# A change to a kernel

A Trainium2 kernel in raw Bass. Each change is traced through the code before it is run; then its result is given, and at the end why.

## The inputs

From the reference program:

~~~python
kernel_name = 'mk_xattn_ffn_d1_seqx_r2_7ed6f2'
~~~

The reference program's inputs, by name, type and shape:

~~~text
x: float32 [16, 224, 512]
ctx_1024: float32 [16, 750, 512]
L0_xattn_Wq: float32 [512, 512]
L0_xattn_Wk: float32 [512, 512]
L0_xattn_Wv: float32 [512, 512]
L0_xattn_Wo: float32 [512, 512]
L0_ffn_W_sw: float32 [512, 8]
L0_ffn_b_sw: float32 [8]
L0_ffn_W1: float32 [8, 512, 2048]
L0_ffn_b1: float32 [8, 2048]
L0_ffn_W2: float32 [8, 2048, 512]
L0_ffn_b2: float32 [8, 512]
~~~

## The kernel

This version passes the check below. Parts that the changes do not touch are left out, as marked.

~~~python
from contextlib import ExitStack
import concourse.bass as bass
from concourse import mybir
ALU = mybir.AluOpType
ACT = mybir.ActivationFunctionType
AX_X = mybir.AxisListType.X
F32 = mybir.dt.float32
F32R = mybir.dt.float32r
BF16 = mybir.dt.bfloat16
I32 = mybir.dt.int32
U32 = mybir.dt.uint32
P = 128
EPS = 1e-5
STRETCH = 2.0 ** 0.5 / 1.41421
NOWHERE = 65536.0
C_ID, C_LOW, C_ONE, C_BASE, C_RANK, C_TOK, C_END = 0, 128, 240, 352, 368, 384, 386
def wait_alone(eng, sem, count, settled):
    if not isinstance(count, int):
        count = eng.compute_val(count)
        eng.wait_ge(settled, 1)
    eng.wait_ge(sem, count)
def later(eng, sem, count):
    if not (isinstance(count, int) and count <= 0):
        eng.wait_ge(sem, count)
MID_LINKS = 30
class Links:
    def __init__(self, eng, sem):
        self.eng, self.sem, self.base, self.n = eng, sem, 0, 0
    def __call__(self, instruction):
        instruction.then_inc(self.sem, 1)
        self.n += 1
    def count(self):
        return self.base + self.n
    def done(self):
        self.eng.wait_ge(self.sem, self.count())
class Shapes:
    def __init__(self, x, ctx_t, w1, w2):
        self.B, self.L, self.D = x.shape
        self.S = ctx_t.shape[3]
        self.H, self.HD = 16, 32
        self.E, self.CH = w1.shape[0], w1.shape[1]
# ... lines 42 to 44 left out
        self.CAP = self.T // self.E
        self.TP = 112
        self.NT = self.L // self.TP
        self.KC = self.D // P
        self.SP = 125
        self.NS = self.S // self.SP
        self.G = self.H // 4
        self.HALF = self.S // 2
def whole(nc, sh, x, ctx_t, wk_t, wv_t, wq_t, wo_t, w_sw, b_sw, w1, w2, b1, b2, consts, table, xrows, loads, out):
    B, L, D, S, KC, G, NS, TP, NT = sh.B, sh.L, sh.D, sh.S, sh.KC, sh.G, sh.NS, sh.TP, sh.NT
    SP, HALF, HD, E, CAP, T = sh.SP, sh.HALF, sh.HD, sh.E, sh.CAP, sh.T
    NI = G * NS
    SCALE = float(HD) ** -0.5
    KQ = 12 * 16
    PV, PB = 3, 5
    CH, FC = sh.CH, sh.FC
    NST = CAP // TP
    NF = FC // P
    FT = CH * NF
    with ExitStack() as ctx:
        def sb(name, shape, dt=F32):
            return ctx.enter_context(nc.sbuf_tensor(name, shape, dt))
        def sem(name):
            return ctx.enter_context(nc.semaphore(name))
        ps_s = ctx.enter_context(nc.psum_tensor("ps_scores", [P, 2, 2, 512], F32))
        ps_h = ctx.enter_context(nc.psum_tensor("ps_four", [P, 4, 512], F32))
        ps_o, ps_a, ps_b, ps_c = (ps_h[:, n, :] for n in range(4))
        ps_y = ps_s[:].rearrange("p a b n -> p (a b) n")
# ... lines 73 to 76 left out
        low16 = sb("low16", [TP, TP], BF16)
# ... lines 78 to 102 left out
        hot = sb("hot", [TP, NT, E])
        hot16 = sb("hot16", [TP, NT, E], BF16)
        sgp = sb("sgp", [TP, NT, E])
        sgn = sb("sgn", [TP, NT, E])
# ... lines 107 to 113 left out
        blank = sb("blank", [P, T // P], I32)
        b1_sb = sb("b1_sb", [P, E, FT])
        b1s = sb("b1s", [P, E, FT])
        gelu_first = sb("gelu_first", [TP, NT])
        tok = sb("tok", [TP, NST], I32)
        tok_next = sb("tok_next", [TP, NST], I32)
        def over(stack, name, shape, dt=F32):
            return stack.enter_context(nc.sbuf_tensor(name, shape, dt))
        def gap(stack, name, size):
            over(stack, name, [P, size])
        with ExitStack() as past:
            w_hl = {n: over(past, f"w{n}_hl", [P, 2, KC, D], F32R) for n in "qvk"}
            w_hl["o"] = wo_hl
            ctx_hl = over(past, "ctx_hl", [P, 2, KC, S], F32R)
            v_sb = over(past, "v_sb", [P, NS, D])
            kq_hl = over(past, "kq_hl", [P, 2, 2, 4 * L], F32R)
            q_st = over(past, "q_st", [P, 4, G, L], F32R)
            k_st = over(past, "k_st", [P, 2, 4, S], F32R)
            probs = over(past, "probs", [P, PB, 4, L])
        w1_raw = over(ctx, "w1_raw", [P, 4, KC, FC])
        w2_raw = over(ctx, "w2_raw", [P, 4, NF, D])
        w1_hl = over(ctx, "w1_hl", [P, 2, 2, KC, FC], F32R)
        w2_hl = over(ctx, "w2_hl", [P, 2, 2, NF, D], F32R)
        y_side = over(ctx, "y_side", [P, KC, CAP])
        gap(ctx, "gap_ctx", 2 * KC * S - 4 * NF * D - KC * CAP)
        xs_in = over(ctx, "xs_in", [TP, NST, D])
        hid = over(ctx, "hid", [P, 2, CAP])
        gap(ctx, "gap_v", NS * D - NST * D - 2 * CAP)
        hid_hl = over(ctx, "hid_hl", [P, 4, 2, CAP], F32R)
        xs_hl = over(ctx, "xs_hl", [P, 2, KC, CAP], F32R)
        res = over(ctx, "res", [TP, NST, D])
        res_b = over(ctx, "res_b", [TP, NST, D])
        b2_sb = over(ctx, "b2_sb", [TP, 1, D])
        gap(ctx, "gap_k", 8 * S - (2 * NST + 1) * D)
        y_sb = over(ctx, "y_sb", [TP, NST, D])
        cst_in, router_in = sem("cst_in"), sem("router_in")
        w_in = [sem(f"w_in{i}") for i in range(10)]
        raw_in = [sem(f"raw_in{k}") for k in range(4)]
        x_in_s = sem("x_in_s")
        xres_in = sem("xres_in")
        kst_in = [sem("kst_in0"), sem("kst_in1")]
        qst_in = sem("qst_in")
        xrows_kept, out_kept, numbered = sem("xrows_kept"), sem("out_kept"), sem("numbered")
        k_proj, v_proj, q_proj = sem("k_proj"), sem("v_proj"), sem("q_proj")
        xn_turned, wo_out, x2_turned = sem("xn_turned"), sem("wo_out"), sem("x2_turned")
        logits_out, pos_out = sem("logits_out"), sem("pos_out")
        scores_out, pv_out = sem("scores_out"), sem("pv_out")
        w_hi, w_lo = sem("w_hi"), sem("w_lo")
        ctx_hi, ctx_lo, first_hi = sem("ctx_hi"), sem("ctx_lo"), sem("first_hi")
        k_hi, k_lo, q_hi, q_lo = sem("k_hi"), sem("k_lo"), sem("q_hi"), sem("q_lo")
        xnt_hi, xnt_lo, o_hi, o_lo = sem("xnt_hi"), sem("xnt_lo"), sem("o_hi"), sem("o_lo")
# ... lines 165 to 169 left out
        counts_read = sem("counts_read")
        blank_set = sem("blank_set")
        var1_ready, var2_ready = sem("var1_ready"), sem("var2_ready")
        rstd1_ready, rstd2_ready = sem("rstd1_ready"), sem("rstd2_ready")
        xn_ready, x2_ready, xn2_ready = sem("xn_ready"), sem("x2_ready"), sem("xn2_ready")
        z_ready, hot_ready, rows_ready = sem("z_ready"), sem("hot_ready"), sem("rows_ready")
        rows_scaled, placed = sem("rows_scaled"), sem("placed")
        dve_link, pool_link = sem("dve_link"), sem("pool_link")
        xs_in_s, res_in, b2_in = sem("xs_in_s"), sem("res_in"), sem("b2_in")
        tok_in, tok_kept, blanked = sem("tok_in"), sem("tok_kept"), sem("blanked")
        b1_in = sem("b1_in")
        w1_in = [sem(f"w1_in{i}") for i in range(4)]
        w2_in = [sem(f"w2_in{i}") for i in range(4)]
        stored = sem("stored")
        b1_scaled = sem("b1_scaled")
        xs_turned, xs_hi, xs_lo = sem("xs_turned"), sem("xs_hi"), sem("xs_lo")
        w1_hi, w1_lo, w2_hi, w2_lo = sem("w1_hi"), sem("w1_lo"), sem("w2_hi"), sem("w2_lo")
        h_out, gelu_done, h_hi, h_lo = sem("h_out"), sem("gelu_done"), sem("h_hi"), sem("h_lo")
        y_chunk, y_ready = sem("y_chunk"), sem("y_ready")
        y_kept, y_turned = sem("y_kept"), sem("y_turned")
        res_ready = sem("res_ready")
        ident = cst[0:TP, C_ID:C_ID + TP]
        three = ((0, 0), (0, 1), (1, 0))
        def as_weights(t, dims):
            return t.rearrange(f"p {dims} -> p ({dims})")[:, 0:KC * D].rearrange("p (c d) -> p c d", d=D)
        HALVES = (slice(0, D // 2), slice(D // 2, D))
        ALL = slice(0, KC)
        as_halves = raw[:].rearrange("p a s -> p (a s)")[:, 0:KC * D // 2].rearrange("p (c d) -> p c d", d=D // 2)
        W_STEPS = tuple(("k", slice(k, k + 1), HALVES[0], v_sb[:, k:k + 1, HALVES[0]]) for k in range(KC))
        W_STEPS += tuple(("q", ALL, cols, as_weights(rows_all[:], "a b")[:, :, cols]) for cols in HALVES)
        W_STEPS += tuple(("v", slice(k, k + 2), slice(0, D), as_weights(probs[:], "a b c")[:, k:k + 2, :]) for k in (0, 2))
# ... lines 201 to 204 left out
        K_BUF, Q_BUF = (0, 0, 1, 0), 1
        def ctx_raw(k, first=False):
            if first and k >= 2:
                return aside[:, KC * D + (k - 2) * S:KC * D + (k - 1) * S]
            return raw[:, k, :] if k < 2 else (x_in_all, x_res_all)[k - 2][:].rearrange("p i d -> p (i d)")[:, 0:S]
        def k_bank(b, g, h):
            if isinstance(b, int) and b == 0 and g == 1:
                return (ps_c, ps_o)[h]
            return ((ps_a, ps_b), (ps_b, ps_c), (ps_b, ps_a), (ps_c, ps_a))[g][h]
        def o_out(g):
            return ps_o if g < G - 1 else ps_c
        def v_bank(b, t):
            if isinstance(b, int) and b == 0:
                return (ps_a, ps_b, ps_c)[t % 3]
            return (ps_b, ps_c, ps_a, ps_a, ps_b, ps_c)[t]
        turn_bank, q_bank = (ps_b, ps_c), (ps_a, ps_b)
        first_turn = (ps_s[:, 0, 0, :], ps_s[:, 1, 0, :])
        x2_bank = (ps_a, ps_c)
        o_bank = (ps_c, ps_a)
        def hold(eng, s, count):
            wait_alone(eng, s, count, mhalf_set)
        def after(eng, s, count):
            if not (isinstance(count, int) and count <= 0):
                hold(eng, s, count)
        def x_rows(b):
            return x[b].rearrange("(i p) d -> p i d", p=TP)
        def slot_tokens(e):
            return table.rearrange("(e i p) o -> e p (i o)", e=E, p=TP)[e]
        block = ctx.enter_context(nc.Block())
        @block.sync
        def _(sp):
            sources = {"k": wk_t, "q": wq_t, "v": wv_t, "o": wo_t}
            def load_weights(n):
                name, chunks, cols, place = W_STEPS[n]
                sp.dma_start(place, sources[name][:, chunks, cols]).then_inc(w_in[n], 16)
            for k in range(KC):
                load_weights(W_K + k)
                sp.dma_start(ctx_raw(k, True), ctx_t[0, k]).then_inc(raw_in[k], 16)
                if k == 2:
                    sp.dma_start(x_in, x_rows(0)).then_inc(x_in_s, 16)
# ... lines 245 to 251 left out
            def stack_k(b, g):
                hold(sp, k_hi, 8 * b + 2 * g + 2)
                after(sp, scores_out, NI * b + NS * (g - 1))
                for s, part in enumerate((0, 0, 1)):
                    if part == 1:
                        hold(sp, k_lo, 8 * b + 2 * g + 2)
                    for j in range(4):
                        sp.dma_start(k_st[32 * s:32 * s + 32, g % 2, j, :].bitcast(F32),
                                     kq_hl[32 * j:32 * j + 32, K_BUF[g], part, 0:S].bitcast(F32)).then_inc(kst_in[g % 2], 16)
            def stack_q(b):
                hold(sp, q_lo, 2 * b + 2)
                after(sp, scores_out, NI * b)
                for j in range(4):
                    for s, part in enumerate((0, 1, 0)):
                        sp.dma_start(q_st[32 * s:32 * s + 32, j, :, :].rearrange("p g l -> p (g l)").bitcast(F32),
                                     kq_hl[32 * j:32 * j + 32, Q_BUF, part, :].bitcast(F32)).then_inc(qst_in, 16)
            def body(b, last=False, first=False):
                if first:
# ... lines 270 to 275 left out
                    hold(sp, w_lo, W_O)
                else:
                    stack_q(b)
                    stack_k(b, 0)
# ... lines 280 to 293 left out
                stack_k(b, 3)
                if not last:
                    hold(sp, xn_turned, 2 * b + 4)
                    sp.dma_start(ctx_raw(2), ctx_t[b + 1, 2]).then_inc(raw_in[2], 16)
                if not last:
                    hold(sp, ctx_lo, 4 * b + 8)
                sp.dma_start(x_res, x_rows(b)).then_inc(xres_in, 16)
            body(0, first=True)
            with sp.Fori(1, B - 1) as b:
                body(b)
            body(B - 1, last=True)
            def load_chunk(e, c):
                if not (isinstance(e, int) and e == 0 and c < 4):
                    hold(sp, w1_lo, CH * e + c - 3)
                    hold(sp, w2_lo, CH * e + c - 3)
                sp.dma_start(w1_raw[:, c % 4], w1[e, c]).then_inc(w1_in[c % 4], 16)
                sp.dma_start(w2_raw[:, c % 4], w2[e, c]).then_inc(w2_in[c % 4], 16)
            def load_tokens(e):
                after(sp, tok_kept, e)
                sp.dma_start(tok_next[:], slot_tokens(e), allow_slow_non_contiguous=True).then_inc(tok_in, 16)
            def load_bias(e):
                after(sp, res_ready, e)
                sp.dma_start(b2_sb[:, 0, :], b2[e].partition_broadcast(TP)).then_inc(b2_in, 16)
            hold(sp, q_proj, 2 * B)
            hold(sp, v_proj, NS * B)
            for c in range(4):
                load_chunk(0, c)
            sp.dma_start(b1_sb[:], b1).then_inc(b1_in, 16)
            hold(sp, scores_out, NI * B)
            load_bias(0)
            load_chunk(0, 4)
            hold(sp, numbered, 16 + 16 * NT * B)
            load_tokens(0)
            def expert(e, first=False, last=False):
                for c in range(5 if first else 4, CH):
                    load_chunk(e, c)
                    if c == 5 and not last:
                        load_tokens(e + 1)
                if not last:
                    for c in range(4):
                        load_chunk(e + 1, c)
                    load_bias(e + 1)
            expert(0, first=True)
            with sp.Fori(1, E - 1) as e:
                expert(e)
            expert(E - 1, last=True)
        @block.gpsimd
        def _(pool):
            link = Links(pool, pool_link)
            nc.gpsimd.memset(mhalf[:], -0.5).then_inc(mhalf_set, 1)
            def split_hi(b):
                first = isinstance(b, int) and b == 0
                for k in range(2 if first else 0, KC):
                    hold(pool, raw_in[k], 16 * (b + 1))
                    if k == 0:
                        after(pool, k_proj, 8 * b)
                    nc.gpsimd.tensor_copy(ctx_hl[:, 0, k, :], ctx_raw(k, first)).then_inc(ctx_hi, 2 if first else 1)
            def inverse_std(ready, done, mv, var, rstd, n):
                hold(pool, ready, n + 1)
                link(nc.gpsimd.tensor_scalar(var[:], mv[:, :, 1], EPS, None, ALU.add))
                hold(pool, pool_link, link.count())
                nc.gpsimd.tensor_tensor(rstd[:], var[:], mhalf[:], ALU.pow).then_inc(done, 1)
            def token_rows(r):
                return slice(r * L, (r + 1) * L) if isinstance(r, int) else bass.ds(r * L, L)
            def scatter(r):
                hold(pool, rows_scaled, NT * (r + 1))
# ... lines 360 to 375 left out
            def body(b, first=False, last=False):
                if not first:
                    inverse_std(var2_ready, rstd2_ready, mv2, var2, rstd2, b - 1)
                if not last:
                    inverse_std(var1_ready, rstd1_ready, mv1, var1, rstd1, b + 1)
                if not last:
                    split_hi(b + 1)
                if not first:
                    scatter(b - 1)
# ... lines 385 to 397 left out
            def gather(e, dst, src, index, done):
                for i in range(NST):
                    pool.indirect_dma_start(
                        out=dst[:, i, :], out_offset=None, in_=src,
                        in_offset=bass.IndirectOffsetOnAxis(ap=index[:, i:i + 1].bitcast(U32), axis=0),
                        bounds_check=T - 1, oob_is_err=False).then_inc(done, 16)
            def gather_slots(e):
                hold(pool, tok_in, 16 * (e + 1))
                after(pool, xs_turned, KC * e)
                gather(e, xs_in, xrows, tok_next, xs_in_s)
            def store(e):
                for i in range(NST):
                    hold(pool, y_ready, NST * (e + 1) + i + 1)
                    pool.indirect_dma_start(
                        out=out, out_offset=bass.IndirectOffsetOnAxis(ap=tok[:, i:i + 1].bitcast(U32), axis=0),
                        in_=y_sb[:, i, :], in_offset=None, bounds_check=T - 1, oob_is_err=False).then_inc(stored, 16)
            def expert(e, first=False, last=False):
                if not first:
                    store(e - 1)
                    hold(pool, stored, 16 * NST * e)
                hold(pool, xs_in_s, 16 * NST * (e + 1))
                nc.gpsimd.tensor_copy(tok[:], tok_next[:]).then_inc(tok_kept, 1)
                hold(pool, tok_kept, e + 1)
                gather(e, res, out, tok, res_in)
                if not last:
                    gather_slots(e + 1)
                hold(pool, res_in, 16 * NST * (e + 1))
                hold(pool, b2_in, 16 * (e + 1))
                nc.gpsimd.tensor_tensor(res_b[:], res[:], b2_sb[:, 0:1, :].broadcast_to([TP, NST, D]),
                                        ALU.add).then_inc(res_ready, 1)
# ... lines 428 to 438 left out
        def _(act):
            def weights(n):
                name, chunks, cols, place = W_STEPS[n]
                act.wait_ge(w_in[n], 16)
                nc.scalar.copy(w_hl[name][:, 0, chunks, cols], place).then_inc(w_hi, 1)
            act.wait_ge(mhalf_set, 1)
            nc.scalar.activation(sgp[:, :, 0], mhalf[:], ACT.Sigmoid)
            for n in range(W_K, W_K + KC):
                weights(n)
            def k_split(b, g, h):
                if h == 0:
                    if g == 0:
                        later(act, kst_in[1], KQ * 2 * b)
                    elif g == 1:
                        act.wait_ge(kst_in[0], KQ * (2 * b + 1))
                    elif g == 2:
                        act.wait_ge(qst_in, KQ * (b + 1))
                    else:
                        act.wait_ge(kst_in[1], KQ * (2 * b + 1))
                act.wait_ge(k_proj, 8 * b + 2 * g + h + 1)
                bank = k_bank(b, g, h)
                nc.scalar.copy(kq_hl[:, K_BUF[g], 0, h * HALF:(h + 1) * HALF], bank[:, h:h + HALF]).then_inc(k_hi, 1)
            def turned(b, i, source, done, sem_in):
                act.wait_ge(sem_in, 2 * b + i + 1)
                dst = tok_hl[:, 0, :, i * TP:(i + 1) * TP]
                nc.scalar.copy(dst, source[:, 0:KC * TP].rearrange("p (c t) -> p c t", t=TP)).then_inc(done, 1)
            def values(b, t):
                act.wait_ge(v_proj, NS * b + t + 1)
                nc.scalar.copy(v_sb[0:SP, t, :], v_bank(b, t)[0:SP, :]).then_inc(v_ready, 1)
            def queries(b, i):
                act.wait_ge(q_proj, 2 * b + i + 1)
                if i == 0 and not (isinstance(b, int) and b == 0):
                    act.wait_ge(kst_in[0], KQ * 2 * b)
                nc.scalar.activation(kq_hl[:, Q_BUF, 0, 2 * L * i:2 * L * (i + 1)], q_bank[i][:, 0:2 * L],
                                     ACT.Copy, scale=SCALE).then_inc(q_hi, 1)
            def sigmoid(b, i):
                act.wait_ge(scores_out, NI * b + i + 1)
                nc.scalar.activation(probs[0:SP, i % PB].rearrange("p (a h) l -> p a (h l)", a=2),
                                     ps_s[0:SP, i % 2, :, 0:2 * L], ACT.Sigmoid).then_inc(probs_ready, 1)
            def attended(b, g):
                act.wait_ge(pv_out, NI * b + NS * (g + 1))
                nc.scalar.copy(o_hl[:, 0, g, :], o_out(g)[:, 0:L]).then_inc(o_hi, 1)
            def router(r):
                act.wait_ge(z_ready, r + 1)
                nc.scalar.activation(sgp[:], zed[:], ACT.Sigmoid).then_inc(router_sig, 1)
                nc.scalar.activation(sgn[:], zed[:], ACT.Sigmoid, scale=-1.0).then_inc(router_sig, 1)
            def body(b, first=False, last=False):
                if first:
# ... lines 487 to 502 left out
                    for t in (2, 3, 4, 5):
                        values(b, t)
                else:
                    k_split(b, 0, 1)
                    for t in (0, 1, 2):
# ... lines 508 to 519 left out
                        turned(b - 1, i, x2_bank[i], x2t_hi, x2_turned)
                    if not first and i == 9:
                        router(b - 1)
                    if not last and i == 11:
                        turned(b + 1, 0, turn_bank[0], xnt_hi, xn_turned)
                        turned(b + 1, 1, turn_bank[1], xnt_hi, xn_turned)
                    if not last and i in (15, 20):
                        queries(b + 1, i // 20)
                if not last:
                    k_split(b + 1, 0, 0)
                attended(b, G - 1)
            def split_w1(e, c):
                act.wait_ge(w1_in[c % 4], 16 * (2 * e + c // 4 + 1))
                if not (isinstance(e, int) and e == 0 and c < 2):
                    act.wait_ge(h_out, FT * e + NF * (c - 1))
                nc.scalar.copy(w1_hl[:, c % 2, 0], w1_raw[:, c % 4]).then_inc(w1_hi, 1)
            def split_w2(e, c):
                act.wait_ge(w2_in[c % 4], 16 * (2 * e + c // 4 + 1))
                if not (isinstance(e, int) and e == 0 and c < 2):
                    act.wait_ge(y_chunk, CH * e + c - 1)
                nc.scalar.copy(w2_hl[:, c % 2, 0], w2_raw[:, c % 4]).then_inc(w2_hi, 1)
            def split_slots(e):
                for k in range(KC):
                    act.wait_ge(xs_turned, KC * e + k + 1)
                    nc.scalar.copy(xs_hl[:, 0, k, :], ps_h[:, k, 0:CAP]).then_inc(xs_hi, 1)
            def keep_outputs(e):
                act.wait_ge(y_chunk, CH * (e + 1))
                for k in range(KC):
                    if k == 0 and not (isinstance(e, int) and e == 0):
                        act.wait_ge(y_turned, e)
                    nc.scalar.copy(y_side[:, k, :], ps_y[:, k, 0:CAP]).then_inc(y_kept, 1)
            def gelu(e, f):
                act.wait_ge(h_out, FT * e + f + 1)
                if not (isinstance(e, int) and e == 0 and f < 2):
                    act.wait_ge(h_lo, FT * e + f - 1)
                nc.scalar.activation(hid[:, f % 2, :], ps_h[:, f % 4, 0:CAP], ACT.Gelu,
                                     bias=b1s[:, e, f:f + 1],
                                     scale=STRETCH).then_inc(gelu_done, 1)
            def expert(e, first=False, last=False):
                for c in range(CH):
                    if not (last and c == CH - 1) and not (first and c == 0):
                        split_w1(e + (c + 1) // CH, (c + 1) % CH)
                    if c == 0 and not first:
                        keep_outputs(e - 1)
                    for f in (NF * c, NF * c + 1):
                        gelu(e, f)
                    if c == CH - 1 and not last:
                        split_slots(e + 1)
                    if not (last and c == CH - 1) and not (first and c == 0):
                        split_w2(e + (c + 1) // CH, (c + 1) % CH)
            body(0, first=True)
            with act.Fori(1, B - 1) as b:
                body(b)
            body(B - 1, last=True)
            act.wait_ge(k_proj, 8 * B)
            act.wait_ge(v_proj, NS * B)
            for c in range(2):
                split_w1(0, c)
# ... lines 578 to 580 left out
            router(B - 1)
            act.wait_ge(b1_in, 16)
            nc.scalar.activation(b1s[:], b1_sb[:], ACT.Copy, scale=STRETCH).then_inc(b1_scaled, 1)
            act.wait_ge(b1_scaled, 1)
            nc.scalar.activation(gelu_first[:], mhalf[:], ACT.Gelu)
            split_slots(0)
            expert(0, first=True)
            with act.Fori(1, E - 1) as e:
                expert(e)
            expert(E - 1, last=True)
            keep_outputs(E - 1)
        @block.vector
        def _(dve):
            v = nc.vector
            link = Links(dve, dve_link)
            def less(dst, whole, hi, scale=None):
                if scale is None:
                    return v.tensor_tensor(dst, whole, hi.bitcast(F32), ALU.subtract)
                return v.scalar_tensor_tensor(out=dst, in0=whole, scalar=scale, in1=hi.bitcast(F32),
                                              op0=ALU.mult, op1=ALU.subtract)
            v.memset(cum[:], 0.0).then_inc(counts_read, 1)
            v.memset(blank[:], int(NOWHERE)).then_inc(blank_set, 1)
            def split_lo(b, chunks=range(KC)):
                for k in chunks:
                    dve.wait_ge(ctx_hi, 4 * b + k + 1)
                    less(ctx_hl[:, 1, k, :], ctx_raw(k), ctx_hl[:, 0, k, :]).then_inc(ctx_lo, 1)
            def norm_stats(src, st, mv, ready, waits=()):
                for s, c in waits:
                    later(dve, s, c)
                for i in range(NT):
                    link(v.bn_stats(st[:, i, :], src(i)))
                hold(dve, dve_link, link.count())
                for i in range(NT):
                    ins = v.bn_aggr(mv[:, i, :], st[:, i, :])
                    if i < NT - 1:
                        link(ins)
                    else:
                        ins.then_inc(ready, 1)
            def norm1_stats(b):
                norm_stats(lambda i: x_in[:, i, :], st1, mv1, var1_ready, ((x_in_s, 16 * (b + 1)),))
            def norm1(b):
                dve.wait_ge(rstd1_ready, b + 1)
                for i in range(NT):
                    v.tensor_scalar(x_in[:, i, :], x_in[:, i, :], mv1[:, i, 0:1], rstd1[:, i:i + 1],
                                    ALU.subtract, ALU.mult).then_inc(xn_ready, 1)
            def k_split(b, g, h):
                dve.wait_ge(k_hi, 8 * b + 2 * g + h + 1)
                cols = slice(h * HALF, (h + 1) * HALF)
                less(kq_hl[:, K_BUF[g], 1, cols], k_bank(b, g, h)[:, h:h + HALF],
                     kq_hl[:, K_BUF[g], 0, cols]).then_inc(k_lo, 1)
            def turned(b, i, source, ready, done):
                dve.wait_ge(ready, 2 * b + i + 1)
                cols = slice(i * TP, (i + 1) * TP)
                less(tok_hl[:, 1, :, cols], source[:, 0:KC * TP].rearrange("p (c t) -> p c t", t=TP),
                     tok_hl[:, 0, :, cols]).then_inc(done, 1)
            def queries(b, i):
                dve.wait_ge(q_hi, 2 * b + i + 1)
                cols = slice(2 * L * i, 2 * L * (i + 1))
                less(kq_hl[:, Q_BUF, 1, cols], q_bank[i][:, 0:2 * L], kq_hl[:, Q_BUF, 0, cols], SCALE).then_inc(q_lo, 1)
            def attended(b, g):
                dve.wait_ge(o_hi, G * b + g + 1)
                less(o_hl[:, 1, g, :], o_out(g)[:, 0:L], o_hl[:, 0, g, :]).then_inc(o_lo, 1)
            def residual(r, i, banks=o_bank):
                if i == 0:
                    dve.wait_ge(xres_in, 16 * (r + 1))
                dve.wait_ge(wo_out, 2 * r + i + 1)
                v.tensor_tensor(rows[:, i, D:2 * D], banks[i][0:TP, 0:D], x_res[:, i, :],
                                ALU.add).then_inc(x2_ready, 1)
            def norm2_stats(r):
                norm_stats(lambda i: rows[:, i, D:2 * D], st2, mv2, var2_ready, ((x2_ready, 2 * r + 2),))
            def norm2(r):
                dve.wait_ge(rstd2_ready, r + 1)
                later(dve, out_kept, 16 * r)
                later(dve, xrows_kept, 16 * r)
                for i in range(NT):
                    v.tensor_scalar(xn2[:, i, :], rows[:, i, D:2 * D], mv2[:, i, 0:1], rstd2[:, i:i + 1],
                                    ALU.subtract, ALU.mult).then_inc(xn2_ready, 1)
            def wide(t, n=E):
                return t[:, :, None].broadcast_to([TP, NT, n])
# ... lines 660 to 663 left out
            def choose(r, bank):
# ... lines 665 to 678 left out
                link.done()
                v.tensor_tensor(hot16[:], cand[:], wide(best), ALU.is_equal).then_inc(hot_ready, 1)
                link(v.tensor_tensor(hot[:], cand[:], wide(best), ALU.is_equal))
            def scale_tokens(r):
# ... lines 683 to 702 left out
            def final(i):
                return v.scalar_tensor_tensor(out=xn2[:, i, :], in0=rows[:, i, 0:D], scalar=dropped[:, i:i + 1],
                                              in1=rows[:, i, D:2 * D], op0=ALU.mult, op1=ALU.add)
# ... lines 706 to 731 left out
            def weights(n):
                name, chunks, cols, place = W_STEPS[n]
                dve.wait_ge(w_hi, n + 1)
                less(w_hl[name][:, 1, chunks, cols], place, w_hl[name][:, 0, chunks, cols]).then_inc(w_lo, 1)
            for k in range(KC):
                weights(W_K + k)
                if k < 2:
                    dve.wait_ge(raw_in[k], 16)
                    v.tensor_copy(ctx_hl[:, 0, k, :], ctx_raw(k, True)).then_inc(first_hi, 1)
                    dve.wait_ge(first_hi, k + 1)
                else:
                    dve.wait_ge(ctx_hi, 2 * (k - 1))
                less(ctx_hl[:, 1, k, :], ctx_raw(k, True), ctx_hl[:, 0, k, :]).then_inc(ctx_lo, 1)
            def last_tables():
                dve.wait_ge(cst_in, 16)
                dve.wait_ge(router_in, 32)
                v.memset(sw_hl[:].bitcast(I32), 0).then_inc(prep, 1)
                dve.wait_ge(prep, 1)
                v.tensor_copy(sw_hl[:, :, 0:E], sw_raw[:]).then_inc(prep, 1)
                dve.wait_ge(prep, 2)
                less(sw_hl[:, :, E:2 * E], sw_raw[:], sw_hl[:, :, 0:E]).then_inc(prep, 1)
                v.tensor_copy(low16[:], cst[0:TP, C_LOW:C_LOW + TP]).then_inc(prep, 1)
                v.tensor_copy(one16[:], cst[0:TP, C_ONE:C_ONE + TP]).then_inc(prep, 1)
            def body(b, first=False, last=False):
# ... lines 756 to 811 left out
                attended(b, 3)
            def split_w1(e, c):
                dve.wait_ge(w1_hi, CH * e + c + 1)
                less(w1_hl[:, c % 2, 1], w1_raw[:, c % 4], w1_hl[:, c % 2, 0]).then_inc(w1_lo, 1)
            def split_w2(e, c):
                dve.wait_ge(w2_hi, CH * e + c + 1)
                less(w2_hl[:, c % 2, 1], w2_raw[:, c % 4], w2_hl[:, c % 2, 0]).then_inc(w2_lo, 1)
            def split_slots(e):
                for k in range(KC):
                    dve.wait_ge(xs_hi, KC * e + k + 1)
                    less(xs_hl[:, 1, k, :], ps_h[:, k, 0:CAP], xs_hl[:, 0, k, :]).then_inc(xs_lo, 1)
            def split_hidden(e, f):
                dve.wait_ge(gelu_done, FT * e + f + 1)
                if not (isinstance(e, int) and e == 0 and f < 4):
                    dve.wait_ge(y_chunk, CH * e + f // 2 - 1)
                v.tensor_copy(hid_hl[:, f % 4, 0, :], hid[:, f % 2, :]).then_inc(h_hi, 1)
                dve.wait_ge(h_hi, FT * e + f + 1)
                less(hid_hl[:, f % 4, 1, :], hid[:, f % 2, :], hid_hl[:, f % 4, 0, :]).then_inc(h_lo, 1)
            def results(e):
                dve.wait_ge(y_chunk, CH * (e + 1))
                dve.wait_ge(y_kept, KC * (e + 1))
                dve.wait_ge(y_turned, e + 1)
                dve.wait_ge(res_ready, e + 1)
                for i in range(NST):
                    v.scalar_tensor_tensor(out=y_sb[:, i, :], in0=ps_y[0:TP, i, :], scalar=1.0 / STRETCH,
                                           in1=res_b[:, i, :], op0=ALU.mult, op1=ALU.add).then_inc(y_ready, 1)
            def expert(e, first=False, last=False):
                for c in range(CH):
                    if not (last and c == CH - 1) and not (first and c == 0):
                        split_w1(e + (c + 1) // CH, (c + 1) % CH)
                    for f in (NF * c, NF * c + 1):
                        split_hidden(e, f)
                    if c == 0 and not first:
                        results(e - 1)
                    if c == CH - 1 and not last:
                        split_slots(e + 1)
                    if not (last and c == CH - 1) and not (first and c == 0):
                        split_w2(e + (c + 1) // CH, (c + 1) % CH)
            body(0, first=True)
            start = link.n
            with dve.Fori(1, B - 1) as b:
# ... lines 853 to 855 left out
            link.base, link.n = start + MID_LINKS * (B - 2), 0
            body(B - 1, last=True)
            split_w1(0, 0)
            split_w2(0, 0)
# ... lines 860 to 872 left out
            dve.wait_ge(probs_ready, NI * B)
            for i in range(NST):
                v.memset(ps_y[:, i, :], 0.0).then_inc(y_ready, 1)
            split_slots(0)
            expert(0, first=True)
            with dve.Fori(1, E - 1) as e:
                expert(e)
# ... lines 880 to 882 left out
        def _(pe):
# ... lines 884 to 908 left out
            def project_v(b, t):
                for k in range(KC):
                    if isinstance(b, int) and b == 0 and t == 0:
                        pe.wait_ge(w_lo, W_V + k // 2 + 1)
                    for n, (a, c) in enumerate(three):
                        last = mm(v_bank(b, t)[0:SP, :], ctx_hl[:, a, k, t * SP:(t + 1) * SP], w_hl["v"][:, c, k, :],
                                  start=(k == 0 and n == 0), stop=(k == KC - 1 and n == 2))
                last.then_inc(v_proj, 1)
            def project_q(b, i, parts=(0, 1)):
                for part in parts:
                    g = 2 * i + part
                    for k in range(KC):
                        for n, (a, c) in enumerate(three):
                            last = mm(q_bank[i][:, part * L:(part + 1) * L], w_hl["q"][:, a, k, g * P:(g + 1) * P],
                                      tok_hl[:, c, k, :], start=(k == 0 and n == 0), stop=(k == KC - 1 and n == 2))
                if 1 in parts:
                    last.then_inc(q_proj, 1)
            def project_o(r, i, bank):
                for g in range(G):
                    for n, (a, c) in enumerate(three):
                        last = mm(bank[0:TP, :], o_hl[:, a, g, i * TP:(i + 1) * TP], w_hl["o"][:, c, g, :],
                                  start=(g == 0 and n == 0), stop=(g == G - 1 and n == 2))
                last.then_inc(wo_out, 1)
            def turn(src, i, bank, done):
                for k in range(KC):
                    last = nc.tensor.transpose(bank[:, k * TP:(k + 1) * TP], src[:, i, k * P:(k + 1) * P], ident)
                last.then_inc(done, 1)
# ... lines 936 to 947 left out
            def attend(b, i, last=False):
                g, t = divmod(i, NS)
                if i == 0:
                    pe.wait_ge(v_ready, NS * (b + 1))
                if t == 0:
                    if g < G - 1:
# ... lines 954 to 962 left out
            Q_AT = (14, 15, 17, 20)
            def route(r, bank):
                pe.wait_ge(x2t_lo, 2 * r + 2)
                for i in range(NT):
                    for k in range(KC):
                        for a in (0, 1):
                            last = mm(bank[0:TP, i * P:(i + 1) * P], tok_hl[:, a, k, i * TP:(i + 1) * TP],
                                      sw_hl[:, k, :], start=(k == 0 and a == 0), stop=(k == KC - 1 and a == 1))
                last.then_inc(logits_out, 1)
            def count(r, bank):
                pe.wait_ge(hot_ready, r + 1)
                bank = bank[:, 2 * L:512]
                mm(bank[0:TP, 0:E], low16[:], hot16[:, 0, :], start=True, stop=True)
                mm(bank[0:TP, E:2 * E], low16[:], hot16[:, 1, :], start=True, stop=False)
                mm(bank[0:TP, E:2 * E], one16[:], hot16[:, 0, :], start=False, stop=True)
                mm(bank[0:TP, 2 * E:3 * E], one16[:], hot16[:, 0, :], start=True, stop=False)
                mm(bank[0:TP, 2 * E:3 * E], one16[:], hot16[:, 1, :], start=False, stop=True).then_inc(pos_out, 1)
            def body(b, first=False, last=False):
                if first:
# ... lines 982 to 1002 left out
                else:
# ... lines 1004 to 1015 left out
                    project_v(b, 2)
                    pe.wait_ge(v_ready, NS * b + 1)
                    project_k(b, 1, 0)
                    pe.wait_ge(v_ready, NS * b + 2)
                    project_k(b, 1, 1)
                    pe.wait_ge(v_ready, NS * b + 3)
                    project_v(b, 3)
                    pe.wait_ge(k_lo, 8 * b + 3)
# ... lines 1024 to 1026 left out
                for i in range(NI):
                    scores(b, i)
                    if not first:
                        if i == 0:
                            pe.wait_ge(v_ready, NS * b + 4)
                            pe.wait_ge(xn2_ready, 2 * b - 1)
                            turn(xn2, 0, x2_bank[0], x2_turned)
                            pe.wait_ge(v_ready, NS * b + 5)
                        if i == 1:
                            pe.wait_ge(v_ready, NS * b + 6)
                            pe.wait_ge(xn2_ready, 2 * b)
                            turn(xn2, 1, x2_bank[1], x2_turned)
# ... lines 1039 to 1078 left out
                for n in range(NI - PV, NI):
                    attend(b, n)
            body(0, first=True)
            pe.wait_ge(w_lo, W_O + 1)
            pe.wait_ge(prep, 5)
            with pe.Fori(1, B - 1) as b:
                body(b)
            body(B - 1, last=True)
            r = B - 1
            pe.wait_ge(k_lo, 8 * B)
            pe.wait_ge(o_lo, G * B)
            project_o(r, 0, ps_b)
            project_o(r, 1, ps_a)
            pe.wait_ge(xn2_ready, 2 * r + 1)
            turn(xn2, 0, ps_c, x2_turned)
            pe.wait_ge(xn2_ready, 2 * r + 2)
            turn(xn2, 1, ps_b, x2_turned)
            route(r, ps_a)
            count(r, ps_c)
            def turn_slots(e):
                pe.wait_ge(xs_in_s, 16 * NST * (e + 1))
                for k in range(KC):
                    if not (isinstance(e, int) and e == 0):
                        pe.wait_ge(gelu_done, FT * e - KC + k + 1)
                    for i in range(NST):
                        last = nc.tensor.transpose(ps_h[:, k, i * TP:(i + 1) * TP], xs_in[:, i, k * P:(k + 1) * P], ident)
                    last.then_inc(xs_turned, 1)
            def hidden(e, c, tiles=NST, later=0):
                n_slots = tiles * TP
                pe.wait_ge(w1_lo, CH * e + c + 1 + later)
                for m in range(NF):
                    f = NF * c + m
                    if c < 2:
                        pe.wait_ge(xs_lo, KC * (e + 1))
                    else:
                        pe.wait_ge(gelu_done, FT * e + f - 3 + NF * later)
                    for k in range(KC):
                        for n, (a, d) in enumerate(three):
                            last = mm(ps_h[:, f % 4, 0:n_slots], w1_hl[:, c % 2, a, k, m * P:(m + 1) * P],
                                      xs_hl[:, d, k, 0:n_slots], start=(k == 0 and n == 0), stop=(k == KC - 1 and n == 2))
                    last.then_inc(h_out, 1)
            def outputs(e, c, tiles, parts=range(NF), later=0):
                if 0 in parts:
                    pe.wait_ge(w2_lo, CH * e + c + 1 + later)
                for m in parts:
                    f = NF * c + m
                    pe.wait_ge(h_lo, FT * e + f + 1 + NF * later)
                    for i in range(1 if tiles == 1 else KC):
                        if f == 0:
                            pe.wait_ge(y_ready, NST * e + i + 1)
                        for n, (a, d) in enumerate(three):
                            if tiles == 1:
                                out_rows, left, right = ps_y[0:TP, 0, :], hid_hl[:, f % 4, a, 0:TP], w2_hl[:, c % 2, d, m, :]
                            else:
                                out_rows = ps_y[:, i, 0:tiles * TP]
                                left = w2_hl[:, c % 2, d, m, i * P:(i + 1) * P]
                                right = hid_hl[:, f % 4, a, 0:tiles * TP]
                            last = mm(out_rows, left, right, start=(f == 0 and n == 0), stop=(f == FT - 1 and n == 2),
                                      skip_group_check=True)
                            if tiles == 1 and f == FT - 1 and n == 1:
                                last.then_inc(y_turned, 1)
                if NF - 1 in parts:
                    last.then_inc(y_chunk, 1)
            def turn_outputs(e, tiles):
                pe.wait_ge(y_kept, KC * (e + 1))
                for i in range(tiles):
                    for k in range(KC):
                        last = nc.tensor.transpose(ps_y[0:TP, i, k * P:(k + 1) * P], y_side[:, k, i * TP:(i + 1) * TP],
                                                   cst[:, C_ID:C_ID + P])
                last.then_inc(y_turned, 1)
            def arm(e, tiles, last):
                for c in range(2):
                    hidden(e, c + 1, tiles)
                    outputs(e, c, tiles)
                with pe.Fori(0, (CH - 4) // 2) as p:
                    for c in range(2, 4):
                        hidden(e, c + 1, tiles, 2 * p)
                        outputs(e, c, tiles, later=2 * p)
                hidden(e, CH - 1, tiles)
                outputs(e, CH - 2, tiles, (0,))
                if not last:
                    turn_slots(e + 1)
                outputs(e, CH - 2, tiles, (1,))
                outputs(e, CH - 1, tiles)
                if not last:
                    hidden(e + 1, 0)
                if tiles > 1:
                    turn_outputs(e, tiles)
            def expert(e, last=False):
                load = pe.value_load(loads[0:1, bass.ds(e, 1)])
                with pe.If(load <= TP):
                    arm(e, 1, last)
                with pe.Else():
                    with pe.If(load <= 3 * TP):
                        arm(e, 3, last)
                    with pe.Else():
                        arm(e, NST, last)
            turn_slots(0)
            hidden(0, 0)
            pe.wait_ge(loads_ready, 1)
            with pe.Fori(0, E - 1) as e:
                expert(e)
            expert(E - 1, last=True)
def cross_attention_experts(nc, x, ctx_t, wq_t, wk_t, wv_t, wo_t, w_sw, b_sw, w1, b1, w2, b2, consts, out):
    sh = Shapes(x, ctx_t, w1, w2)
    table = nc.dram_tensor("table", (sh.T, 1), I32, kind="Internal").ap()
    xrows = nc.dram_tensor("xrows", (sh.T, sh.D), F32, kind="Internal").ap()
    out_rows = out.rearrange("b l d -> (b l) d")
    with nc.sbuf_tensor("loads", [1, sh.E], I32) as loads:
        whole(nc, sh, x, ctx_t, wk_t, wv_t, wq_t, wo_t, w_sw, b_sw, w1, w2, b1, b2, consts, table, xrows, loads, out_rows)
def _constants(tokens_per_tile, experts, capacity):
    import numpy as np
    tp = tokens_per_tile
    c = np.zeros((P, C_END), np.float32)
    c[:, C_ID:C_ID + P] = np.eye(P)
    c[:tp, C_LOW:C_LOW + tp] = np.triu(np.ones((tp, tp)), 1)
    c[:tp, C_ONE:C_ONE + tp] = 1
    c[:, C_BASE:C_BASE + 2 * experts] = np.tile(np.arange(experts) * capacity, 2)
    c[:, C_RANK:C_RANK + 2 * experts] = np.tile(experts - np.arange(experts), 2)
    c[:, C_TOK] = np.arange(P)
    c[:, C_TOK + 1] = np.arange(P) + tp
    return c
def kernel(x, ctx_1024, L0_xattn_Wq, L0_xattn_Wk, L0_xattn_Wv, L0_xattn_Wo, L0_ffn_W_sw, L0_ffn_b_sw,
           L0_ffn_W1, L0_ffn_b1, L0_ffn_W2, L0_ffn_b2):
# ... lines 1203 to 1205 left out
    B, L, D = x.shape
    S = ctx_1024.shape[1]
    E, _, F = L0_ffn_W1.shape
    KC, CH = D // P, F // 256
    def columns(w):
        return np.asarray(w).T.reshape(KC, P, -1).transpose(1, 0, 2)
    arrays = {
        "x": np.asarray(x),
# ... lines 1214 to 1226 left out
    ins = {n: nc.dram_tensor(n, a.shape, mybir.dt.from_np(a.dtype), kind="ExternalInput").ap() for n, a in arrays.items()}
    out = nc.dram_tensor("out", (B, L, D), F32, kind="ExternalOutput").ap()
# ... lines 1229 to 1232 left out
~~~

## The check

Each version is built for the chip and then run in the instruction-level simulator with its race detector on. The run must end, and the outputs must be finite and agree with the reference within bounds. A version can fail by a data race, a semaphore race, a deadlock, NaN or inf, wrong values, a read of memory that it has not written, or a refusal by the build. The simulator fills memory that was never written with NaN and refuses most reads of bytes that still belong to an earlier tile. The race detector takes semaphore waits and drains, with what follows from them, as order. Queue order serves between TensorE's matmuls and transposes, except in the row-tile case below; on another engine it does not order a compute instruction's write after an earlier compute instruction's read, whatever the distance. It also counts as data races, when nothing orders them, two engines on one PSUM bank and 32-partition quadrant, reads included; two matmuls from different row tiles of one tiling mode into one bank and quadrant; and two Pool instructions in which different Q7 cores both read or both write the same 16 partitions, the cores being counted from each operand's start partition. A wait on an engine's compute instruction covers its earlier compute instructions. Most reads of SBUF or PSUM bytes last written under another tensor's name are refused, padding included.

## Change 1, to the kernel above

~~~diff
--- before.py
+++ after.py
@@ -137,15 +137,16 @@
         y_side = over(ctx, "y_side", [P, KC, CAP])
         gap(ctx, "gap_ctx", 2 * KC * S - 4 * NF * D - KC * CAP)
         xs_in = over(ctx, "xs_in", [TP, NST, D])
-        hid = over(ctx, "hid", [P, 2, CAP])
-        gap(ctx, "gap_v", NS * D - NST * D - 2 * CAP)
+        gap(ctx, "gap_v", NS * D - NST * D)
         hid_hl = over(ctx, "hid_hl", [P, 4, 2, CAP], F32R)
         xs_hl = over(ctx, "xs_hl", [P, 2, KC, CAP], F32R)
         res = over(ctx, "res", [TP, NST, D])
         res_b = over(ctx, "res_b", [TP, NST, D])
         b2_sb = over(ctx, "b2_sb", [TP, 1, D])
-        gap(ctx, "gap_k", 8 * S - (2 * NST + 1) * D)
+        xs_one = over(ctx, "xs_one", [P, KC, TP])
+        gap(ctx, "gap_k", 8 * S - (2 * NST + 1) * D - KC * TP)
         y_sb = over(ctx, "y_sb", [TP, NST, D])
+        hid = over(ctx, "hid", [P, 4, CAP])
         cst_in, router_in = sem("cst_in"), sem("router_in")
         w_in = [sem(f"w_in{i}") for i in range(10)]
         raw_in = [sem(f"raw_in{k}") for k in range(4)]
@@ -182,7 +183,7 @@
         w2_in = [sem(f"w2_in{i}") for i in range(4)]
         stored = sem("stored")
         b1_scaled = sem("b1_scaled")
-        xs_turned, xs_hi, xs_lo = sem("xs_turned"), sem("xs_hi"), sem("xs_lo")
+        xs_turned, xs_hi, xs_lo, xs_kept = sem("xs_turned"), sem("xs_hi"), sem("xs_lo"), sem("xs_kept")
         w1_hi, w1_lo, w2_hi, w2_lo = sem("w1_hi"), sem("w1_lo"), sem("w2_hi"), sem("w2_lo")
         h_out, gelu_done, h_hi, h_lo = sem("h_out"), sem("gelu_done"), sem("h_hi"), sem("h_lo")
         y_chunk, y_ready = sem("y_chunk"), sem("y_ready")
@@ -306,6 +307,7 @@
                 if not (isinstance(e, int) and e == 0 and c < 4):
                     hold(sp, w1_lo, CH * e + c - 3)
                     hold(sp, w2_lo, CH * e + c - 3)
+                    hold(sp, y_chunk, CH * e + c - 3)
                 sp.dma_start(w1_raw[:, c % 4], w1[e, c]).then_inc(w1_in[c % 4], 16)
                 sp.dma_start(w2_raw[:, c % 4], w2[e, c]).then_inc(w2_in[c % 4], 16)
             def load_tokens(e):
@@ -321,9 +323,9 @@
             sp.dma_start(b1_sb[:], b1).then_inc(b1_in, 16)
             hold(sp, scores_out, NI * B)
             load_bias(0)
-            load_chunk(0, 4)
             hold(sp, numbered, 16 + 16 * NT * B)
             load_tokens(0)
+            load_chunk(0, 4)
             def expert(e, first=False, last=False):
                 for c in range(5 if first else 4, CH):
                     load_chunk(e, c)
@@ -541,6 +543,7 @@
             def split_slots(e):
                 for k in range(KC):
                     act.wait_ge(xs_turned, KC * e + k + 1)
+                    nc.scalar.copy(xs_one[:, k, :], ps_h[:, k, 0:TP]).then_inc(xs_kept, 1)
                     nc.scalar.copy(xs_hl[:, 0, k, :], ps_h[:, k, 0:CAP]).then_inc(xs_hi, 1)
             def keep_outputs(e):
                 act.wait_ge(y_chunk, CH * (e + 1))
@@ -550,9 +553,10 @@
                     nc.scalar.copy(y_side[:, k, :], ps_y[:, k, 0:CAP]).then_inc(y_kept, 1)
             def gelu(e, f):
                 act.wait_ge(h_out, FT * e + f + 1)
-                if not (isinstance(e, int) and e == 0 and f < 2):
-                    act.wait_ge(h_lo, FT * e + f - 1)
-                nc.scalar.activation(hid[:, f % 2, :], ps_h[:, f % 4, 0:CAP], ACT.Gelu,
+                if not (isinstance(e, int) and e == 0 and f < 4):
+                    act.wait_ge(h_lo, FT * e + f - 3)
+                    act.wait_ge(y_chunk, CH * e + f // 2 - 1)
+                nc.scalar.activation(hid[:, f % 4, :], ps_h[:, f % 4, 0:CAP], ACT.Gelu,
                                      bias=b1s[:, e, f:f + 1],
                                      scale=STRETCH).then_inc(gelu_done, 1)
             def expert(e, first=False, last=False):
@@ -824,9 +828,9 @@
                 dve.wait_ge(gelu_done, FT * e + f + 1)
                 if not (isinstance(e, int) and e == 0 and f < 4):
                     dve.wait_ge(y_chunk, CH * e + f // 2 - 1)
-                v.tensor_copy(hid_hl[:, f % 4, 0, :], hid[:, f % 2, :]).then_inc(h_hi, 1)
+                v.tensor_copy(hid_hl[:, f % 4, 0, :], hid[:, f % 4, :]).then_inc(h_hi, 1)
                 dve.wait_ge(h_hi, FT * e + f + 1)
-                less(hid_hl[:, f % 4, 1, :], hid[:, f % 2, :], hid_hl[:, f % 4, 0, :]).then_inc(h_lo, 1)
+                less(hid_hl[:, f % 4, 1, :], hid[:, f % 4, :], hid_hl[:, f % 4, 0, :]).then_inc(h_lo, 1)
             def results(e):
                 dve.wait_ge(y_chunk, CH * (e + 1))
                 dve.wait_ge(y_kept, KC * (e + 1))
@@ -1103,6 +1107,35 @@
                     for i in range(NST):
                         last = nc.tensor.transpose(ps_h[:, k, i * TP:(i + 1) * TP], xs_in[:, i, k * P:(k + 1) * P], ident)
                     last.then_inc(xs_turned, 1)
+            def loaded(e, c, w_in, passed):
+                pe.wait_ge(w_in[c % 4], 16 * (2 * e + c // 4 + 1 + passed))
+            def hidden_whole(e, c, later=0, passed=0):
+                loaded(e, c, w1_in, passed)
+                pe.wait_ge(xs_kept, KC * (e + 1))
+                for m in range(NF):
+                    f = NF * c + m
+                    if c < 2:
+                        pe.wait_ge(xs_lo, KC * (e + 1))
+                    else:
+                        pe.wait_ge(gelu_done, FT * e + f - 3 + NF * later)
+                    for k in range(KC):
+                        last = mm(ps_h[:, f % 4, 0:TP], w1_raw[:, c % 4, k, m * P:(m + 1) * P], xs_one[:, k, :],
+                                  start=(k == 0), stop=(k == KC - 1))
+                    last.then_inc(h_out, 1)
+            def outputs_whole(e, c, parts=range(NF), later=0, passed=0):
+                if 0 in parts:
+                    loaded(e, c, w2_in, passed)
+                for m in parts:
+                    f = NF * c + m
+                    pe.wait_ge(gelu_done, FT * e + f + 1 + NF * later)
+                    if f == 0:
+                        pe.wait_ge(y_ready, NST * e + 1)
+                    if f == FT - 1:
+                        pe.wait_ge(y_kept, KC * e)
+                    last = mm(ps_y[0:TP, 0, :], hid[:, f % 4, 0:TP], w2_raw[:, c % 4, m, :],
+                              start=(f == 0), stop=(f == FT - 1), skip_group_check=True)
+                if NF - 1 in parts:
+                    last.then_inc(y_chunk, 1)
             def hidden(e, c, tiles=NST, later=0):
                 n_slots = tiles * TP
                 pe.wait_ge(w1_lo, CH * e + c + 1 + later)
@@ -1141,11 +1174,27 @@
                     last.then_inc(y_chunk, 1)
             def turn_outputs(e, tiles):
                 pe.wait_ge(y_kept, KC * (e + 1))
+                if tiles == 1:
+                    mm(ps_y[0:TP, 1, 0:E], low16[:], hot16[:, 0, :], start=True, stop=True,
+                       skip_group_check=True).then_inc(y_turned, 1)
+                    return
                 for i in range(tiles):
                     for k in range(KC):
                         last = nc.tensor.transpose(ps_y[0:TP, i, k * P:(k + 1) * P], y_side[:, k, i * TP:(i + 1) * TP],
                                                    cst[:, C_ID:C_ID + P])
                 last.then_inc(y_turned, 1)
+            def arm_one(e, last):
+                hidden_whole(e, 1)
+                outputs_whole(e, 0)
+                for c in range(1, CH - 1):
+                    hidden_whole(e, c + 1)
+                    outputs_whole(e, c)
+                if not last:
+                    turn_slots(e + 1)
+                outputs_whole(e, CH - 1)
+                if not last:
+                    hidden(e + 1, 0)
+                turn_outputs(e, 1)
             def arm(e, tiles, last):
                 for c in range(2):
                     hidden(e, c + 1, tiles)
@@ -1167,7 +1216,7 @@
             def expert(e, last=False):
                 load = pe.value_load(loads[0:1, bass.ds(e, 1)])
                 with pe.If(load <= TP):
-                    arm(e, 1, last)
+                    arm_one(e, last)
                 with pe.Else():
                     with pe.If(load <= 3 * TP):
                         arm(e, 3, last)
~~~

### Trace

1. The hunks, in diff order.
- `hid` leaves the v region, grows from 2 to 4 slots and goes after `y_sb`. `gap_v` is refigured. `xs_one` [P, KC, TP] enters the k region and `gap_k` shrinks.
- New semaphore `xs_kept`.
- `load_chunk` also holds on `y_chunk`. `load_chunk(0, 4)` moves behind `load_tokens(0)`.
- ACT `split_slots` adds a copy of `ps_h[:, k, 0:TP]` to `xs_one`. `gelu` writes slot f%4 and waits on `h_lo` and `y_chunk`.
- DVE `split_hidden` reads slot f%4.
- PE gains `loaded`, `hidden_whole`, `outputs_whole`, `arm_one`, and a one-tile `turn_outputs` with a dummy matmul into `ps_y` bank 1. Loads up to TP take `arm_one`.

2. Sizes. H=16, HD=32 and four transposed chunks give D=512, KC=4, G=4. `C_BASE` to `C_RANK` spans 16 = 2E, so E=8. `v_bank` names 6 tiles, so NS=6, S=750. NT=2, L=224. The 3*TP arm and 512-column banks fit CAP=448, NST=4. `2 * e + c // 4 + 1` fits CH=8; NF=2, FT=16.

3. Layout in fp32 words. The v region is xs_in 2048 + gap 1024 = 3072 = NS*D, so `hid_hl` stays in place. The k region is 2048+2048+512+448+944 = 6000 = 8*S. The `probs` area has 5*4*224 = 4480 words; `y_sb` 2048 + `hid` 1792 = 3840. The peak does not grow.

4. Do the new places still hold live data? `hid` lies over `probs`, last read by PE `attend`. `gelu(0, 0)` waits for `h_out` 1, from a matmul issued after every attend, and a wait covers PE's earlier work. `xs_one` lies over `k_st`, read by `scores`; ACT writes it after `xs_turned`, later on PE still. Both are written under their own names before PE reads: `xs_one` through `wait_ge(xs_kept, KC*(e+1))`, `hid` through `gelu_done`.

5. Can `split_slots(e+1)` overwrite `xs_one` under PE? The last read is `hidden_whole(e, 7)`, before `turn_slots(e+1)` in `arm_one`, and the copy waits for `xs_turned`. In PSUM, DVE touches bank k only after `xs_hi`, whose copy follows the `xs_one` copy on ACT. `hidden(e+1, 0)` waits for all of `xs_lo`.

6. `hid` reuse. At f=4, `h_lo` >= 16e+1 means DVE finished f=0, and `y_chunk` >= 8e+1 means chunk 0 left PE. At f=15: `h_lo` 16e+12 covers f=11, `y_chunk` 8e+6 covers chunk 5. For the next expert f=0 needs 8(e+1)-1, chunk 6, holding f=12, the former user of slot 0; f=2 needs 8(e+1), covering f=14. The reuse counts match exactly.

7. Raw weights. PE `loaded` waits for 16*(2e + c//4 + 1): chunk 0 of expert 0 needs 16, chunk 4 needs 32, chunk 7 of e needs 16*(2e+2). A reload of the slot holds on `y_chunk` >= 8e+c-3, meaning chunk c-4's outputs, which come after its hidden matmuls. ACT and DVE readers stay covered by `w1_lo` and `w2_lo`. Could increments of two DMAs mix in one wait? The second is issued only after `w1_lo`/`w2_lo` of the first, which required its full 16. The count is unambiguous.

8. Does SP starve anyone? `load_chunk(0, 4)` holds for `y_chunk` 1, which needs tokens; `load_tokens(0)` is now ahead of it. ACT trip c splits chunk c+1, whose load needs outputs c-3, needing gelu 2c-5 at most: already issued. Loads of expert e+1 chunks 0 to 3 need `y_chunk` 8e+5 to 8e+8. ACT takes chunk 0 in trip 7 before gelu 14; outputs 4 need gelu 9 only. Chunk 3 is taken in trip 2 of the next expert. `load_bias(e+1)` waits behind it; its consumer is Pool's add in `expert(e+1)`, whose result goes to `results(e+1)`, an expert later. No cycle there.

9. End of `arm_one(e)`. `turn_outputs` waits for `y_kept` 4(e+1). ACT reaches `keep_outputs(e)` after `split_slots(e+1)`, `split_w2(e+1, 0)` (chunk 6 done) and `split_w1(e+1, 1)` (`h_out` 16(e+1), done). It needs `y_chunk` 8(e+1), issued earlier on PE. For e=7 the final `keep_outputs` serves. `turn_slots(e+1)` needs gelu 15, which needs `y_chunk` 8e+6, before it on PE. `y_kept` KC*e at f=15 is already met through the prior turn. Thus PE proceeds.

10. PSUM bank 1. `arm_one` waits only for `y_ready` 4e+1, i.e. the read of bank 0 in `results(e-1)`. Does the dummy matmul race with the DVE read of bank 1, or `keep_outputs(e)` with reads of banks 1 to 3? DVE runs `results(e-1)` in trip 0 after hidden splits 0 and 1 and before split 2. `gelu(e, 6)` waits for `h_lo` 16e+3, split 2, so it covers those reads. `keep_outputs(e)` and, through `y_kept`, the dummy matmul follow that gelu. The doubt ends at that count.

11. Bank 0: `results(e-1)` itself waited for `y_kept` 4e, so `y_ready` 4e+1 covers both ACT's and DVE's read. The group starts once at f=0 and nothing else writes bank 0 until f=15. The Trainium skill says `first_mm` clears bits across its bank and quadrants; the dummy's is bank 1 only, and later groups or transposes there overwrite.

12. Values. `outputs_whole` gives tokens by D, `hid[:, f%4, 0:TP]` against [128, 512] weights, one bank. Results still divide by STRETCH. Dummy values in bank 1 are finite (`low16`, `hot16` are written) and reach only slots past TP, unused at load <= 112; stores there are bounds-checked. Gelu reads columns 112:448 left by `turn_slots` or `hidden`; PE never uses those of `hid` in this arm. Operands are fp32 from SBUF on both sides. `mm` is left out, but its keyword arguments are already used. Increments per arm agree: `h_out` 16, `y_chunk` 8, `y_turned` 1.

13. Left-out lines: 578-580 and 860-872 hold prologue parts that cannot be checked; `hid` and `xs_one` need nothing from them. No fault was found. The riskiest new access is the dummy matmul into bank 1 without a full `y_ready` wait, closed by `act.wait_ge(h_lo, FT * e + f - 3)` at f=6 plus the `y_kept` wait. The forecast is a pass.

Verdict before the run: it passes the check (chance of passing: 83 in 100).

### Result

The version failed with a data race.

~~~text
RaceCondition: Single-core race (core 0)
WRITE(w1_hl) without proper synchronization with prior op READ(w1_hl) which is DVE instruction #1141, but this WRITE is only synchronized with DVE instructions through #1140.
Prior Instruction I-2540 : DVE TensorTensor wait:S[w1_hi]>=3 out=[dt.float32r@w1_hl_set+1024:[[4096, 128], [1, 1024]]] in=[dt.float32@w1_raw_set+2048:[[4096, 128], [1, 1024]], dt.float32@w1_hl_set:[[4096, 128], [1, 1024]]] op=AluOpType.subtract  update:S[w1_lo]++1
Current Instruction I-1476 : ACT TensorCopy wait:S[h_out]>=6 out=[dt.float32r@w1_hl_set:[[4096, 128], [1, 1024]]] in=[dt.float32@w1_raw_set:[[4096, 128], [1, 1024]]]  update:S[w1_hi]++1
~~~

## Trying a fix

The current ACT copy waits `h_out` 6 = NF*(c-1), so it is `split_w1(0, 4)` writing the high half of `w1_hl` slot 0. The prior DVE subtract waits `w1_hi` 3 and reads raw slot 2: chunk 2's split, still reading that half. Formerly `h_out` implied this read was over, because `hidden` waits for `w1_lo`. `hidden_whole` waits for `w1_in` instead, so after the change's `arm_one(e, last)` call `h_out` proves nothing about DVE. The `h_lo` waits in `gelu` are not recent enough: f=5 reaches split f=1, ahead of chunk 2's. `split_w2` has the same hole, as `outputs_whole` omits `w2_lo`. ACT itself must wait for count CH*e+c-1, DVE's chunk c-2; waiting on PE would tie the raw path back to the splits.

~~~diff
--- before.py
+++ after.py
@@ -535,4 +535,5 @@
                 if not (isinstance(e, int) and e == 0 and c < 2):
                     act.wait_ge(h_out, FT * e + NF * (c - 1))
+                    act.wait_ge(w1_lo, CH * e + c - 1)
                 nc.scalar.copy(w1_hl[:, c % 2, 0], w1_raw[:, c % 4]).then_inc(w1_hi, 1)
             def split_w2(e, c):
@@ -540,4 +541,5 @@
                 if not (isinstance(e, int) and e == 0 and c < 2):
                     act.wait_ge(y_chunk, CH * e + c - 1)
+                    act.wait_ge(w2_lo, CH * e + c - 1)
                 nc.scalar.copy(w2_hl[:, c % 2, 0], w2_raw[:, c % 4]).then_inc(w2_hi, 1)
             def split_slots(e):
~~~

Each count ends at DVE's split of chunk c-2, the last DVE reader of the overwritten high half; the retained `h_out` and `y_chunk` waits cover PE. The new waits could close a cycle, but chunk c-2 is split in DVE trip c-3 and ACT asks in trip c-1, an order the other arms already imposed. For c=0 the count names the previous expert's chunk 6. A second race in the new arm, perhaps through left-out lines, remains the main risk. Chance of passing: 85 in 100.

The patched version passed the check.

The run confirms the `w1_lo` wait; the `w2_lo` wait, sound by recount, was not tested alone, and the patched version was not run on a chip. The order added is what the split slots need, so the fault is cured; ACT can no longer run ahead of DVE's chunk c-2 split. The cause's "proves nothing about DVE" is false: `hidden_whole` waits for `xs_lo`, so `h_out` still proves the slot splits, though not chunk 2's weight split.

## Why change 1 failed

The check's rule decides: between engines, a write after a read needs semaphore order. PE's wait on `w1_lo` or `w2_lo` gave it before the change, and so did `gelu`'s on `h_lo`, two hidden tiles later than now. On a chip nothing orders the pair either, but `arm_one` does not read the split halves of the endangered chunks, and `arm` and `hidden(e + 1, 0)` wait for the splits. Output harm is therefore unlikely (not run).

The trace in hindsight. No step visited the reuse of `w1_hl` and `w2_hl`. Step 7 says "ACT and DVE readers stay covered by `w1_lo` and `w2_lo`". That holds for reloads of the raw buffers, where SP holds on both. ACT's rewrite of the split slots had no such wait of its own.

Step 6 recounted the loosened `h_lo` wait only for `hid`, although the old wait also ordered ACT behind DVE's weight splits. A trace of `split_w1(0, 4)` would also have asked what its load proves: SP's hold for chunk 4 gives `w1_lo` 1, while DVE's split of chunk 2 brings the count to 3. The patched version waits for that 3. Step 13's "No fault was found" and its choice of riskiest access were therefore wrong; the bank 1 order argued in step 10 holds.

To carry over. When a consumer is switched to bypass a buffer, or a semaphore wait is loosened, list every other access that relied on that consumer's count or that wait to be ordered after a third engine's reads or writes, and recount each one.
